# A change to a kernel

A Trainium2 kernel in raw Bass. Each change is traced through the code before it is run; then its result is given, and at the end why.

## The inputs

From the reference program:

~~~python
kernel_name = 'mk_hybrid_d1_jaxref_r4_37da21'
~~~

The reference program's inputs, by name, type and shape:

~~~text
L0_attn_a_x: float32 [2, 2048, 256]
L0_attn_a_Wqkv: float32 [256, 192]
L0_attn_a_Wout: float32 [64, 256]
L0_attn_a_bout: float32 [256]
L0_attn_b_Wq: float32 [256, 256]
L0_attn_b_bq: float32 [256]
L0_attn_b_Wk: float32 [256, 256]
L0_attn_b_bk: float32 [256]
L0_attn_b_Wv: float32 [256, 256]
L0_attn_b_bv: float32 [256]
L0_attn_b_Wo: float32 [256, 256]
L0_attn_b_bo: float32 [256]
L0_ffn_ln_gamma: float32 [256]
L0_ffn_ln_beta: float32 [256]
L0_ffn_abel_w: float32 [256, 256]
L0_ffn_abel_b: float32 [256]
L0_ffn_moe_gate_w: float32 [256, 8]
L0_ffn_moe_gate_b: float32 [8]
L0_ffn_ew1: float32 [8, 256, 512]
L0_ffn_eb1: float32 [8, 512]
L0_ffn_ew2: float32 [8, 512, 256]
L0_ffn_eb2: float32 [8, 256]
L0_ffn_gens: float32 [3, 256, 256]
L0_ffn_gc_w: float32 [512, 1]
L0_ffn_gc_b: float32 [1]
~~~

## The kernel

This version passes the check below. Parts that the changes do not touch are left out, as marked.

~~~python
from collections import namedtuple
from contextlib import ExitStack
import concourse.bass as bass
from concourse import mybir
F32, F32R, BF16, I32 = mybir.dt.float32, mybir.dt.float32r, mybir.dt.bfloat16, mybir.dt.int32
ACT, ALU, AX = mybir.ActivationFunctionType, mybir.AluOpType, mybir.AxisListType
P = 128
EPS = 1e-5
BANK = 512
LOWEST = -3.0e38
Stage = namedtuple("Stage", "sync gpsimd vector scalar tensor norm early_rows turn_rows statistics")
def build(nc, d, out):
    B, N, C = d["L0_attn_a_x"].shape
    HD = d["L0_attn_a_Wout"].shape[0]
    E, _, H = d["L0_ffn_ew1"].shape
    NROT = d["L0_ffn_gens"].shape[0]
    HEADS = 8
    DH = HD // HEADS
    T = B * N
    NT = T // P
    BT = N // P
    KC = C // P
    HC = H // P
    GT = BANK // P
    NG = NT // GT
    SLOTS = 2 * T // P + E - 1
    REGION = T + P
    CW = C + 2
    WORK = 7168
# ... lines 30 to 34 left out
    with ctx:
# ... lines 36 to 38 left out
        def sem(name):
            taken.append(nc.alloc_semaphore(name))
            return taken[-1]
# ... lines 42 to 58 left out
        ew2 = sb("ew2", [P, HC, E, C])
# ... lines 60 to 73 left out
        ident = sb("ident", [P, P])
# ... lines 75 to 91 left out
        work = sb("work", [P, WORK])
        bank = ctx.enter_context(nc.psum_tensor("bank", [P, 8, BANK], F32))
        xg = nc.dram_tensor("slots_in", (E * REGION + P, CW), F32).ap()
        yg = nc.dram_tensor("results", (2 * T + 2 * P * DUMPS, CW), F32).ap()
        low1 = nc.dram_tensor("low1", (E, P, KC * H), F32).ap()
        low2 = nc.dram_tensor("low2", (E, P, HC * C), F32).ap()
# ... lines 98 to 103 stand in the diff
                self.flat, self.at = flat, 0
            def take(self, *shape, dt=F32, rows=P):
                n = 1
                for s in shape:
                    n *= s
                w = n if dt in (F32, I32) else (n + 1) // 2
                v = self.flat[0:rows, self.at:self.at + w]
                self.at += w
                assert self.at <= self.flat.shape[1], self.at
                if dt != F32:
                    v = v.bitcast(dt)
                if len(shape) == 2:
                    v = v.rearrange("p (a b) -> p a b", a=shape[0])
                if len(shape) == 3:
                    v = v.rearrange("p (a b c) -> p a b c", a=shape[0], b=shape[1])
                return v
# ... lines 120 to 123 left out
        wqkv = flat(ab)[:, NT * C - KC * 3 * HD:].rearrange("p (c n) -> p c n", c=KC)
# ... lines 125 to 130 stand in the diff
            return bank[:, b:b + n, :].rearrange("p a b -> p (a b)")
        def copy(eng, o, i, scale=1.0):
            return eng.activation(o, i, ACT.Copy, scale=scale)
        def raised(eng, o, i):
            return eng.activation(o, i, ACT.Copy, bias=1.0)
        def weights():
            a = Arena(flat(xh))
# ... lines 138 to 170 left out
            w_small, w_ew, w_gens, w_proj = sem("w_small"), sem("w_ew"), sem("w_gens"), sem("w_proj")
            zero_ok, zeroed = sem("zero_ok"), sem("blank_tile")
            consts, iotas, order = sem("consts"), sem("iotas"), sem("pool_order")
            drift_ok, ew1_ps, ew1_ok, abw_ps, rows_ok = sem("drift"), sem("ew1_ps"), sem("ew1_centred"), sem("abw_ps"), sem("bias_rows")
            dve = sem("dve_order")
            g_mx, g_row, g_top, g_all, A_ok, AT_ps, AT_ok = sem("g_mx"), sem("g_row"), sem("g_top"), sem("g_all"), sem("A_ok"), sem("AT_ps"), sem("AT_ok")
            horner_ps, X_ok, s_ok = sem("horner_ps"), sem("X_ok"), sem("s_ok")
            A2_ps, A2_ok, A3_ps, A3_ok, A3T_ps, A3T_ok = (sem("A2_ps"), sem("A2_ok"), sem("A3_ps"), sem("A3_ok"),
                                                          sem("A3T_ps"), sem("A3T_ok"))
            poly_ok, b_ok = sem("poly_ok"), sem("b_ok")
            sq_T, ET_ok, sq_Y = sem("sq_T"), sem("ET_ok"), sem("sq_Y")
            rot_T, rot_TS, rot_Y, rot_ok = sem("rot_T"), sem("rot_TS"), sem("rot_Y"), sem("rot_ok")
            eb2_T, eb2_TS, eb2_Y = sem("eb2_T"), sem("eb2_TS"), sem("eb2_Y")
            at_ps, at_ok, vb_ok = sem("at_ps"), sem("at_ok"), sem("vb_ok")
            POLY = 4
# ... lines 186 to 189 left out
            with nc.Block() as block:
                @block.sync
                def _(sp):
# ... lines 193 to 211 left out
                    for q in range(4):
                        ts = slice(q * NT // 4, (q + 1) * NT // 4)
                        sp.dma_start(xs[:, ts, :], d["L0_attn_a_x"].rearrange("b (n p) c -> p (b n) c", p=P)[:, ts, :]
                                     ).then_inc(x_in, 16)
                    sp.dma_start(wqkv, d["L0_attn_a_Wqkv"].rearrange("(c p) n -> p c n", p=P)).then_inc(x_in, 16)
                    sp.dma_start(wout[:], d["L0_attn_a_Wout"]).then_inc(x_in, 16)
                    for b in range(B):
                        sp.dma_start(ctxm[HD:HD + 1, b, :], d["L0_attn_a_bout"].rearrange("(o n) -> o n", o=1)).then_inc(x_in, 16)
# ... lines 220 to 231 left out
                def _(pool):
# ... lines 233 to 246 left out
                    pool.iota(zi, pattern=[[0, 1]], base=2 * T + 2 * P * (DUMPS - 1), channel_multiplier=2).then_inc(iotas, 1)
                    pool.iota(ji, pattern=[[1, SLOTS]], base=0, channel_multiplier=0).then_inc(iotas, 1)
                    then(pool.memset(ident[:], 0.0))
                    select(ident[:], [[-1, P]], 0, 1, ALU.not_equal, 1.0).then_inc(consts, 1)
# ... lines 251 to 400 left out
                def _(pe):
# ... lines 402 to 415 left out
                    pe.transpose(bank[0:1, 7, 0:P], gmx, ident[:]).then_inc(g_row, 1)
# ... lines 417 to 436 left out
                    done = NROT * (POLY - 1)
                    s = pe.value_load(sqi[0:1, 0:1], min_val=1, max_val=24)
                    with pe.Fori(0, s) as i:
                        for m in range(NROT):
                            pe.wait_ge(X_ok, i * NROT + (done + m + 1))
# ... lines 442 to 445 left out
                    pe.wait_ge(X_ok, s * NROT + (done + NROT))
# ... lines 447 to 454 left out
                    pe.wait_ge(w_ew, 16 * (KC + HC))
# ... lines 456 to 489 left out
        def after(eng, semaphore, value):
            if not isinstance(value, int) or value >= 1:
                eng.wait_ge(semaphore, value)
        class Norm:
            def __init__(self, name, arena, ring=2):
# ... lines 495 to 501 left out
                self.stats_ok, self.sums_ok = sem(name + "_stats"), sem(name + "_sums")
                self.var_ok, self.arg_ok, self.root_ok = sem(name + "_var"), sem(name + "_arg"), sem(name + "_root")
            def statistics(self, v, n, tiles):
# ... lines 505 to 510 left out
                v.tensor_tensor(dif, st[:, :, 1], st[:, :, 4], ALU.subtract).then_inc(self.sums_ok, 1)
# ... lines 512 to 519 left out
            def roots(self, pool, n, many=1):
                u = n % self.ring
                at = slice(u * 2 * GT, (u + many) * 2 * GT)
                pool.wait_ge(self.arg_ok, 2 * (n + many))
                pool.tensor_tensor(self.roots_[:, at], self.args[:, at], mhalf[:, 0:1].to_broadcast([P, many * 2 * GT]), ALU.pow).then_inc(self.root_ok, 1)
        class Order:
            def __init__(self, name):
                self.semaphore, self.count = sem(name), 0
            def count_one(self, ins):
                self.count += 1
                ins.then_inc(self.semaphore, 1)
            def settle(self, eng):
                eng.wait_ge(self.semaphore, self.count)
# ... lines 533 to 538 left out
        either = route.take(2 * SLOTS)
# ... lines 540 to 542 left out
        def context():
# ... lines 544 to 552 left out
            nb_ok, ln_ok, lnT_ps, lnT_ok = sem("a_nb"), sem("a_ln"), sem("a_lnT_ps"), sem("a_lnT")
            kvq_ps, vq_ok, kmax_ok, ksh_ok = sem("a_kvq_ps"), sem("a_vq"), sem("a_kmax"), sem("a_kshift")
            kexp_ok, ksum_ok, k_ok, ctx_ps = sem("a_kexp"), sem("a_ksum"), sem("a_k"), sem("a_ctx_ps")
# ... lines 556 to 562 stand in the diff
            rest1 = [fa.take(KC, H) for _ in range(2)]
            rest2 = [fa.take(HH, C) for _ in range(4)]
            high1_ok, rest1_ok, ew1_ok, rest2_ok = sem("high1"), sem("rest1"), sem("ew1"), sem("rest2")
# ... lines 566 to 592 stand in the diff
                    pool.wait_ge(ones_ok, 1)
# ... lines 594 to 596 left out
                def _(v):
                    def rest_first(e):
                        v.wait_ge(high1_ok, KC * (e + 1))
                        after(v, st1[e % 2], 16 * (e // 2))
                        for c in range(KC):
                            v.tensor_tensor(rest1[e % 2][:, c], ew1[:, c, e, :], high1[e % 2][:, c], ALU.subtract).then_inc(rest1_ok, 1)
                    def rest_second(n):
                        e, hs = half(n)
                        v.wait_ge(fold_ok, n + 1)
                        after(v, st2[n % 4], 16 * (n // 4))
                        v.tensor_tensor(rest2[n % 4], bank[:, FY[n % 2], :].rearrange("p (h c) -> p h c", h=HH), ew2[:, hs, e, :],
                                        ALU.subtract).then_inc(rest2_ok, 1)
# ... lines 609 to 619 left out
                    v.wait_ge(x_in, 16 * 8)
# ... lines 621 to 627 stand in the diff
                            h, u = g - 1, (g - 1) % 2
# ... lines 629 to 635 left out
                            v.tensor_tensor(k4, kps, cols(kmax.rearrange("p (t h) -> p t h", t=GT), DH), ALU.subtract
# ... lines 637 to 639 left out
                            v.wait_ge(ksum_ok, 2 * h + 1)
# ... lines 641 to 647 stand in the diff
                        v.tensor_tensor(cm[b], bank[0:HD, 6, b * HD:(b + 1) * HD], hmask[:], ALU.mult).then_inc(cm_ok, 1)
                @block.scalar
                def _(act):
                    def turn(n):
                        act.wait_ge(fold_T, n + 1)
                        after(act, fold_Y, n - 1)
                        copy(act, ew2T[n % 2].rearrange("p c h -> p (c h)"), bank[:, 2, :]).then_inc(fold_TS, 1)
                    def high_first(e, o, signal):
                        for c in range(KC):
                            copy(act, f32r(o[:, c]), ew1[:, c, e, :]).then_inc(signal, 1)
                    def folded(n):
                        e, hs = half(n)
                        act.wait_ge(fold_Y, n + 1)
                        copy(act, f32r(ew2[:, hs, e, :]), bank[:, FY[n % 2], :].rearrange("p (h c) -> p h c", h=HH)).then_inc(fold_ok, 1)
                    for g in range(NG + 1):
                        if g < NG:
                            u = g % 2
# ... lines 665 to 675 stand in the diff
                            after(act, ctx_ps, h - 1)
                            copy(act, qT[0:HD, h * BANK:(h + 1) * BANK], bank[0:HD, 5, :]).then_inc(vq_ok, 1)
                            act.wait_ge(ksh_ok, h + 1)
# ... lines 679 to 686 stand in the diff
                    for b in range(B):
                        act.wait_ge(m_ps, b + 1)
                        copy(act, ctxm[0:HD, b, :], bank[0:HD, b, 0:C], HD ** -0.5).then_inc(m_ok, 1)
# ... lines 690 to 710 stand in the diff
                            pe.wait_ge(ln_ok, GT * (g + 1))
                            after(pe, lnT_ok, g)
                            for c in range(KC):
                                for t in range(GT):
# ... lines 715 to 721 stand in the diff
                            after(pe, ksh_ok, h)
# ... lines 723 to 727 left out
                            for c in range(KC):
                                last = pe.matmul(bank[0:HD, 5, :], wqkv[:, c, 0:HD], lnT[u][:, c, :],
# ... lines 730 to 737 stand in the diff
                            pe.wait_ge(k_ok, h + 1)
                            pe.wait_ge(vq_ok, 2 * (h + 1))
                            for t in range(GT):
                                last = pe.matmul(bank[0:HD, 6, b * HD:(b + 1) * HD], vs[u][:, t, :],
# ... lines 742 to 749 stand in the diff
        def mixture(r):
            at = T if r == 0 else T - 2 * KC * BANK
            xT = Arena(work[:, at:at + 2 * KC * BANK])
            xT = [xT.take(KC, BANK) for _ in range(2)]
            bias = Arena(work[:, at:at + E * C]).take(E, C)
            a = Arena(work[:, (T + 2 * KC * BANK if r == 0 else SMALL):WORK - ROUTE])
# ... lines 756 to 766 left out
            rt = Arena(work[:, 0:T if r == 0 else at])
            prod = rt.take(C, dt=BF16)
            ones, total = rt.take(NT), rt.take(E)
            done = rt.take(E, dt=I32)
            z, gate, shut = ([rt.take(GT) for _ in range(2)] for _ in range(3))
            zz, gw2 = ([rt.take(GT, 2) for _ in range(2)] for _ in range(2))
            BYP = GT - 1
            dg = Arena(work[:, T - 2 * 3 * BYP * P:T])
            assert rt.at <= T - 2 * 3 * BYP * P
            dg = [dg.take(3 * BYP, P) for _ in range(2)]
# ... lines 777 to 782 stand in the diff
            xr = [x.take(CW) for _ in range(RING)]
            xrT = [rows[:, u, :, 0:KC * P] for u in range(2)]
            hid = [x.take(H) for _ in range(2)]
            hidT = [rows[:, u, :, KC * P:] for u in range(2)]
            yr = [x.take(CW) for _ in range(RING)]
            junk = x.take(C)
# ... lines 789 to 799 stand in the diff
            run_ok, d_ok, ed_ok = s("run"), s("d"), s("ed")
            zab_ok = s("zab")
            lg_ps = s("logits_ps")
            tables_ok, padded, scat = s("tables"), s("padded"), s("scattered")
# ... lines 804 to 818 stand in the diff
                dg_ok, mix_ps, last_ok = s("diagonals"), s("mix_ps"), s("last_tile")
# ... lines 820 to 822 left out
            TURNS = (SLOTS - 1 - FIRST) // PASS
            HALF = GT // 2
            assert GT == 4
            TAIL = FIRST + TURNS * PASS
# ... lines 827 to 833 stand in the diff
                with eng.Fori(0, TURNS) as i:
                    run([(i * PASS + k, k % RING, i * ROUNDS + k // RING) for k in range(FIRST, FIRST + PASS)])
                run([(j, j % RING, j // RING) for j in range(TAIL, SLOTS)])
            def is_last(j):
                return isinstance(j, int) and j == SLOTS - 1
            def statistics(v, g):
                if r == 0:
                    for h in range(2):
                        v.wait_ge(att_ps, 2 * g + h + 1)
                        x2 = xs[:, g * GT + 2 * h:g * GT + 2 * h + 2, :].rearrange("p t c -> p (t c)")
                        v.tensor_tensor(x2, x2, bank[:, h, :], ALU.add).then_inc(x1_ok, 1)
                    v.wait_ge(x1_ok, 2 * (g + 1))
# ... lines 846 to 860 left out
            def vector(v):
# ... lines 862 to 871 left out
                def choose(g):
# ... lines 873 to 878 left out
                    v.tensor_scalar(xh[:, tiles(g), C + 1], i1, float(E), None, ALU.add).then_inc(rows_ok, 1)
# ... lines 880 to 882 left out
                    v.tensor_tensor(dtop[:, tiles(g)], m2, m1, ALU.subtract).then_inc(d_ok, 1)
# ... lines 884 to 897 left out
                def dense_gate(g):
                    v.wait_ge(gelu_ok, g + 1)
                    for t in range(g * GT, (g + 1) * GT):
# ... lines 901 to 906 stand in the diff
                if r == 0:
                    statistics(v, 0)
                    statistics(v, 1)
                    v.wait_ge(x_in, STORED)
# ... lines 911 to 915 left out
                for g in range(NG):
# ... lines 917 to 925 left out
                    if g >= 1:
# ... lines 927 to 932 stand in the diff
                v.tensor_copy(tails, ends).then_inc(tables_ok, 1)
# ... lines 934 to 936 left out
                then(v.tensor_tensor_scan(tincl, ones[:, 0:E], ntile, 0.0, ALU.mult, ALU.add))
                sx = cols(sidx[:], E - 1)
                then(v.tensor_tensor(cmpt, sx, tincl[:, 0:E - 1].unsqueeze(1).to_broadcast([P, SLOTS, E - 1]), ALU.is_ge))
                then(v.tensor_reduce(texpf, cmpt, AX.X, ALU.add))
                v.tensor_copy(texp, texpf).then_inc(tables_ok, 1)
                then(v.tensor_tensor(weight, cmpt, ntile[:, 0:E - 1].unsqueeze(1).to_broadcast([P, SLOTS, E - 1]), ALU.mult))
                then(v.tensor_reduce(row, weight, AX.X, ALU.add))
                then(v.tensor_tensor(row, sidx[:], row, ALU.subtract))
                then(v.tensor_scalar(tf, texpf, float(REGION), float(-E * REGION), ALU.mult, ALU.add))
                then(v.scalar_tensor_tensor(row, row, float(P), tf, ALU.mult, ALU.add))
                then(v.tensor_scalar(used, sidx[:], tincl[:, E - 1:E], None, ALU.is_lt))
# ... lines 948 to 964 stand in the diff
                    b = k % RING
                    after(v, y_st[b], 16 * turn)
# ... lines 967 to 992 stand in the diff
                        results_part(j - 1, (k - 1) % RING, turn if k >= 1 else turn - 1)
                        gate_part(j - 1, k - 1)
                    if not is_last(j):
                        route_back(j + 1, k + 1, turn + (k + 1) // RING)
# ... lines 997 to 1046 left out
            def gpsimd(pool):
# ... lines 1048 to 1060 left out
                pool.wait_ge(tables_ok, TROW)
                pool.wait_ge(padded, 16 * E)
                pool.wait_ge(scat, 16 * 2 * NT)
                def fetch(j):
                    at = pool.value_load(trow[0:1, j:j + 1], min_val=0, max_val=E * REGION)
                    pool.dma_start(xr[j % RING], xg[bass.ds(at, P), :]).then_inc(x_ld[j % RING], 16)
                for j in range(RING):
# ... lines 1068 to 1077 stand in the diff
                def spill(g):
                    sp.wait_ge(res_ok, GT * (g + 1))
# ... lines 1080 to 1082 left out
                def fetch_weights(e):
# ... lines 1084 to 1086 left out
                    sp.dma_start(low1_in[:, e].rearrange("p c h -> p (c h)"), low1[e]).then_inc(low_ld, 16)
                    sp.dma_start(low2_in[:, e].rearrange("p h c -> p (h c)"), low2[e]).then_inc(low_ld, 16)
                    if r == 1:
                        sp.dma_start(ew2[:, :, e, :], high2[e].rearrange("p (h c) -> p h c", h=HC)).then_inc(low_ld, 16)
                if r == 0:
# ... lines 1092 to 1114 stand in the diff
                for k in range(RING):
                    sp.wait_ge(y_st[k], 16 * len(range(k, SLOTS, RING)))
# ... lines 1117 to 1119 left out
                y = yg[0:2 * T, :].rearrange("(t p k) c -> p t (k c)", p=P, k=2)
# ... lines 1121 to 1124 left out
                if r == 1:
                    o = out.rearrange("b (n p) c -> p (b n) c", p=P)
                    for g in range(NG):
                        sp.wait_ge(x2_ok, 2 * (g + 1))
                        sp.wait_ge(last_ok, 3 * (g + 1))
# ... lines 1130 to 1135 stand in the diff
                        after(act, ab_ps, g - 1)
                        raised(act, xT[g % 2].rearrange("p c n -> p (c n)"), psum(2, 2)).then_inc(xT_ok, 1)
# ... lines 1138 to 1143 left out
                        copy(act, lg[g % 2], logits).then_inc(lg_ok, 1)
                    if g >= 1:
# ... lines 1146 to 1167 stand in the diff
                for g in range(NG) if r == 1 else ():
# ... lines 1169 to 1185 left out
            def tensor(pe):
                def attend(g):
                    after(pe, x1_ok, 2 * g)
                    for t in range(GT):
                        last = pe.matmul(bank[:, t // 2, (t % 2) * C:(t % 2 + 1) * C],
                                         qT[:, (g * GT + t) * P:(g * GT + t + 1) * P], ctxm[:, g * B // NG, :],
# ... lines 1192 to 1197 stand in the diff
                    return last
                def route(g):
                    pe.wait_ge(xT_ok, g + 1)
                    after(pe, lg_ok, g)
                    for t in range(GT):
                        last = times(logits[:, t, :], g, t, slice(C, C + E))
# ... lines 1204 to 1226 left out
                for g in range(NG + 1):
# ... lines 1228 to 1237 left out
                    if g >= 2:
# ... lines 1239 to 1244 stand in the diff
                pe.wait_ge(xT_ok, NG)
                pe.wait_ge(gelu_ok, NG)
# ... lines 1247 to 1253 stand in the diff
                                         min_val=0, max_val=E - 1)
                def split(o, rows, chunks, high, low, stop):
# ... lines 1256 to 1259 left out
                        last = pe.matmul(o, lo, f32r(high(c)), start=False, stop=(stop and c == chunks[-1]))
# ... lines 1261 to 1287 stand in the diff
                    return split(o, hidT[k % 2], some, lambda c: ew2[:, c, bass.ds(e, 1), :],
                                 lambda c: low2_in[:, bass.ds(e, 1), c, :], some[-1] == HC - 1)
                def down_second(j, k, e):
                    down_part(k, e, range(HC // 2, HC)).then_inc(dn_ps, 1)
# ... lines 1292 to 1328 left out
        def attention(after_it):
# ... lines 1330 to 1351 left out
            y_ld = [sem(f"b_results_loaded{k}") for k in range(3)]
            z_ok, ez_ok, gate_ok, x2_ok = sem("b_z"), sem("b_ez"), sem("b_gate"), sem("b_x2")
            nb_ok, ln_ok, lnT_ps = sem("b_nb"), sem("b_ln"), sem("b_lnT_ps")
            whigh_ok, wlow_ok = sem("b_whigh"), sem("b_wlow")
            khigh_ok, klow_ok, qhigh_ok, vhigh_ok, phigh_ok = (sem("b_khigh"), sem("b_klow"), sem("b_qhigh"), sem("b_vhigh"),
                                                               sem("b_phigh"))
            q_ps, v_ps, q_ok, v_ok = sem("b_q_ps"), sem("b_v_ps"), sem("b_q"), sem("b_v")
            sc_ps, max_ok, exp_ok = sem("b_sc_ps"), sem("b_max"), sem("b_exp")
            pT_ps, pT_ok, pv_ok, inv_ok, x3_ok = sem("b_pT_ps"), sem("b_pT"), sem("b_pv"), sem("b_inv"), sem("b_x3")
# ... lines 1361 to 1363 left out
            at = {x: k for k, x in enumerate(chunks)}
# ... lines 1365 to 1402 left out
            def vector(v):
# ... lines 1404 to 1425 left out
                def gather(g, half):
                    y, a = y_at[place(g)], ab_at[place(g)]
                    some = range(half * GT // 2, (half + 1) * GT // 2)
                    done = 3 * (GT * g + half * GT // 2)
# ... lines 1430 to 1627 left out
            def tensor(pe):
# ... lines 1629 to 1678 left out
                def turn(n, c):
                    k = at[n, c]
                    after(pe, pT_ok, k - 1)
                    for q in range(blocks(n, c)):
                        last = pe.transpose(bank[:, 4 + k % 2, q * P:(q + 1) * P],
                                            prob[n % 2][:, (c * GT + q) * P:(c * GT + q + 1) * P], ident[:])
                    last.then_inc(pT_ps, 1)
# ... lines 1686 to 1696 left out
                def weigh_row(n):
                    turned = n % BT // GT + 1
# ... lines 1699 to 1745 left out
        weights()
# ... lines 1747 to 1752 stand in the diff
            @block.sync
# ... lines 1754 to 1798 left out
~~~

## The check

Each version is built for the chip and then run in the instruction-level simulator with its race detector on. The run must end, and the outputs must be finite and agree with the reference within bounds. A version can fail by a data race, a semaphore race, a deadlock, NaN or inf, wrong values, a read of memory that it has not written, or a refusal by the build. The simulator fills memory that was never written with NaN and refuses most reads of bytes that still belong to an earlier tile. The race detector takes semaphore waits and drains, with what follows from them, as order. Queue order serves between TensorE's matmuls and transposes, except in the row-tile case below; on another engine it does not order a compute instruction's write after an earlier compute instruction's read, whatever the distance. It also counts as data races, when nothing orders them, two engines on one PSUM bank and 32-partition quadrant, reads included; two matmuls from different row tiles of one tiling mode into one bank and quadrant; and two Pool instructions in which different Q7 cores both read or both write the same 16 partitions, the cores being counted from each operand's start partition. A wait on an engine's compute instruction covers its earlier compute instructions. Most reads of SBUF or PSUM bytes last written under another tensor's name are refused, padding included.

## Change 1, to the kernel above

~~~diff
--- before.py
+++ after.py
@@ -98,6 +98,7 @@
         high2 = nc.dram_tensor("high2", (E, P, HC * C), F32).ap()
         xs_out = nc.dram_tensor("residual", (NG, P, GT * C), F32).ap()
         ab_out = nc.dram_tensor("dense", (NG, P, GT * C), F32).ap()
+        turning = nc.dram_tensor("rotation", (P, KC * C), F32).ap()
         x_in = sem("x_in")
         class Arena:
             def __init__(self, flat):
@@ -125,6 +126,23 @@
         R = flat(xh)[:, 0:KC * C].rearrange("p (c j) -> p c j", c=KC)
         def cols(view, bc):
             return view.unsqueeze(len(view.shape)).to_broadcast(list(view.shape) + [bc])
+        HH = HC // 2
+        FOLDS = E
+        def half(n):
+            return n // 2, slice(n % 2 * HH, (n % 2 + 1) * HH)
+        def turn_half(pe, n, b):
+            e, hs = half(n)
+            for c in range(KC):
+                for h in range(HH):
+                    last = pe.transpose(bank[:, b, (c * HH + h) * P:(c * HH + h + 1) * P],
+                                        ew2[:, hs.start + h, e, c * P:(c + 1) * P], ident[:])
+            return last
+        def fold_half(pe, b, turned, rotation):
+            for h in range(HH):
+                for c in range(KC):
+                    last = pe.matmul(bank[:, b, h * C:(h + 1) * C], turned[:, c, h * P:(h + 1) * P], rotation[:, c, :],
+                                     start=(c == 0), stop=(c == KC - 1))
+            return last
         def f32r(view):
             return view.bitcast(F32R)
         def psum(b, n=1):
@@ -556,7 +574,6 @@
             cm_ok, m_ps, ones_ok, m_ok = sem("a_cm"), sem("a_m_ps"), sem("a_ones"), sem("a_m")
             GB = NG // B
             fa = Arena(flat(xh)[:, KC * C:])
-            HH = HC // 2
             ew2T = [fa.take(KC, HH * P) for _ in range(2)]
             fold_T, fold_TS, fold_Y, fold_ok = sem("fold_T"), sem("fold_TS"), sem("fold_Y"), sem("fold_ok")
             high1 = [fa.take(KC, H) for _ in range(2)]
@@ -566,27 +583,25 @@
             st_high = sem("high2_stored")
             st1 = [sem(f"low1_stored{k}") for k in range(2)]
             st2 = [sem(f"low2_stored{k}") for k in range(4)]
-            half = lambda n: (n // 2, slice(n % 2 * HH, (n % 2 + 1) * HH))
             FY = (3, 7)
-            assert 2 * E == 2 * NG
+            assert FOLDS == NG
             with nc.Block() as block:
                 @block.sync
                 def _(sp):
-                    for n in range(2 * E):
-                        e, end = n // 2, n // 2 == E - 1
-                        if n % 2 == 0:
-                            sp.wait_ge(rest1_ok, KC * (e + 1))
-                            sp.dma_start(low1[e], rest1[e % 2].rearrange("p c h -> p (c h)")).then_inc(x_in if end else st1[e % 2], 16)
-                        sp.wait_ge(rest2_ok, n + 1)
-                        sp.dma_start(low2[e][:, n % 2 * HH * C:(n % 2 + 1) * HH * C], rest2[n % 4].rearrange("p h c -> p (h c)")
-                                     ).then_inc(x_in if end else st2[n % 4], 16)
-                        if n % 2:
-                            sp.dma_start(high2[e].rearrange("p (h c) -> p h c", h=HC), ew2[:, :, e, :]).then_inc(x_in if end else st_high, 16)
-                    sp.wait_ge(st_high, 16 * (E - 1))
+                    sp.dma_start(turning, R.rearrange("p c j -> p (c j)")).then_inc(st_high, 16)
+                    for e in range(E):
+                        sp.wait_ge(rest1_ok, KC * (e + 1))
+                        sp.dma_start(low1[e], rest1[e % 2].rearrange("p c h -> p (c h)")).then_inc(x_in if e == E - 1 else st1[e % 2], 16)
+                        sp.wait_ge(rest2_ok, e + 1)
+                        sp.dma_start(low2[e // 2][:, e % 2 * HH * C:(e % 2 + 1) * HH * C], rest2[e % 4].rearrange("p h c -> p (h c)")
+                                     ).then_inc(st2[e % 4], 16)
+                        if e % 2:
+                            sp.dma_start(high2[e // 2].rearrange("p (h c) -> p h c", h=HC), ew2[:, :, e // 2, :]).then_inc(st_high, 16)
+                    sp.wait_ge(st_high, 16 * (1 + FOLDS // 2))
                     for k in range(2):
                         sp.wait_ge(st1[k], 16 * len(range(k, E - 1, 2)))
                     for k in range(4):
-                        sp.wait_ge(st2[k], 16 * len(range(k, 2 * (E - 1), 4)))
+                        sp.wait_ge(st2[k], 16 * FOLDS // 4)
                 @block.gpsimd
                 def _(pool):
                     pool.memset(work[HD:HD + 1, 0:T], 1.0).then_inc(ones_ok, 1)
@@ -621,7 +636,7 @@
                     normalise(0)
                     for g in range(NG + 1):
                         if g >= 1:
-                            rest_second(2 * g - 2)
+                            rest_second(g - 1)
                         if g + 1 < NG:
                             normalise(g + 1)
                         if g >= 1:
@@ -641,7 +656,6 @@
                             v.reciprocal(ksum, ksum).then_inc(ksum_ok, 1)
                             v.wait_ge(ksum_ok, 2 * h + 2)
                             v.tensor_tensor(ks[u], ks[u], cols(ksum, DH), ALU.mult).then_inc(k_ok, 1)
-                            rest_second(2 * g - 1)
                             rest_first(g - 1)
                     v.wait_ge(ctx_ps, NG)
                     for b in range(B):
@@ -665,11 +679,9 @@
                             act.wait_ge(lnT_ps, g + 1)
                             after(act, kvq_ps, g - 1)
                             copy(act, lnT[u].rearrange("p c n -> p (c n)"), psum(0, 2)).then_inc(lnT_ok, 1)
-                            turn(2 * g)
+                            turn(g)
                             after(act, rest1_ok, KC * (g - 1))
                             high_first(g, high1[g % 2], high1_ok)
-                        if g >= 1:
-                            folded(2 * g - 1)
                         if g >= 1:
                             h, u = g - 1, (g - 1) % 2
                             act.wait_ge(kvq_ps, h + 1)
@@ -679,8 +691,7 @@
                             copy(act, vs[u], bank[:, 4, :].rearrange("p (t x) -> p t x", t=GT)[:, :, HD:2 * HD]).then_inc(vq_ok, 1)
                             act.activation(ks[u], ks[u], ACT.Exp).then_inc(kexp_ok, 1)
                         if g < NG:
-                            folded(2 * g)
-                            turn(2 * g + 1)
+                            folded(g)
                         if g >= 1:
                             act.wait_ge(rest1_ok, KC * g)
                             high_first(g - 1, ew1[:, :, g - 1, :], ew1_ok)
@@ -690,21 +701,12 @@
                 @block.tensor
                 def _(pe):
                     def turn(n):
-                        e, hs = half(n)
                         after(pe, fold_TS, n)
-                        for c in range(KC):
-                            for h in range(HH):
-                                last = pe.transpose(bank[:, 2, (c * HH + h) * P:(c * HH + h + 1) * P],
-                                                    ew2[:, hs.start + h, e, c * P:(c + 1) * P], ident[:])
-                        last.then_inc(fold_T, 1)
+                        turn_half(pe, n, 2).then_inc(fold_T, 1)
                     def fold(n):
                         pe.wait_ge(fold_TS, n + 1)
                         after(pe, rest2_ok, n - 1)
-                        for h in range(HH):
-                            for c in range(KC):
-                                last = pe.matmul(bank[:, FY[n % 2], h * C:(h + 1) * C], ew2T[n % 2][:, c, h * P:(h + 1) * P],
-                                                 R[:, c, :], start=(c == 0), stop=(c == KC - 1))
-                        last.then_inc(fold_Y, 1)
+                        fold_half(pe, FY[n % 2], ew2T[n % 2], R).then_inc(fold_Y, 1)
                     for g in range(NG + 2):
                         if g < NG:
                             u = g % 2
@@ -715,7 +717,7 @@
                                     last = pe.transpose(bank[:, c, t * P:(t + 1) * P], ln[u][:, t, c * P:(c + 1) * P],
                                                         ident[:])
                             last.then_inc(lnT_ps, 1)
-                            turn(2 * g)
+                            turn(g)
                         if 1 <= g <= NG:
                             h, u = g - 1, (g - 1) % 2
                             pe.wait_ge(lnT_ok, h + 1)
@@ -730,8 +732,7 @@
                                                  start=(c == 0), stop=(c == KC - 1))
                             last.then_inc(kvq_ps, 1)
                         if g < NG:
-                            fold(2 * g)
-                            turn(2 * g + 1)
+                            fold(g)
                         if g >= 2:
                             h, u = g - 2, (g - 2) % 2
                             b = h // GB
@@ -742,8 +743,6 @@
                                                  ks[u].rearrange("p (t h) e -> p t (h e)", t=GT)[:, t, :],
                                                  start=(h % GB == 0 and t == 0), stop=(h % GB == GB - 1 and t == GT - 1), skip_group_check=True)
                             last.then_inc(ctx_ps, 1)
-                        if g < NG:
-                            fold(2 * g + 1)
                     for b in range(B):
                         pe.wait_ge(cm_ok, b + 1)
                         pe.matmul(bank[0:HD, b, 0:C], cm[b], wout[:], start=True, stop=True).then_inc(m_ps, 1)
@@ -777,6 +776,10 @@
             ntile, tincl, ends = rt.take(E), rt.take(E), rt.take(E)
             cmpn, cmpt, weight = rt.take(E, NT), rt.take(SLOTS, E - 1), rt.take(SLOTS, E - 1)
             tf, row, used = rt.take(SLOTS), rt.take(SLOTS), rt.take(SLOTS)
+            late = Arena(work[:, T - 2304:T])
+            assert rt.at <= T - 2304 or r == 1
+            late_R, late_T = late.take(KC, C), late.take(KC, HH * P)
+            late_rest = [late.take(HH, C) for _ in range(2)]
             RING = 4
             x = Arena(flat(xh))
             x.take(2 * 2 * (KC + HC) * P)
@@ -789,11 +792,14 @@
             back = [x.take(1, dt=I32) for _ in range(RING)]
             spot = [x.take(1) for _ in range(RING)]
             assert RING == DUMPS
+            LATE_FOLDS = 2 * E - FOLDS if r == 0 else 0
             cb = Arena(flat(xh))
             res = [cb.take(GT, 2 * CW).rearrange("p t (k c) -> p t k c", k=2) for _ in range(RING)]
             s = lambda name: sem(f"m{r}_" + name)
             if r == 0:
                 att_ps, x1_ok = s("att_ps"), s("x1")
+                fold_T, fold_TS, fold_Y, fold_ok, rest_ok = s("fold_T"), s("fold_TS"), s("fold_Y"), s("fold"), s("fold_rest")
+                turning_ld, late_st = s("rotation_loaded"), s("folds_stored")
             nb_ok, xh_ok, res_ok = s("nb"), s("xh"), s("res")
             xT_ps, xT_ok, ab_ps, gelu_ok, lg_ok = s("xT_ps"), s("xT"), s("dense_ps"), s("gelu"), s("logits")
             cnt_ok, rank_ps, pos_ok, slot_ok, rows_ok = (s("cnt"), s("rank_ps"), s("pos"), s("slot"), s("rows"))
@@ -804,15 +810,17 @@
             TAILS, TEXP, TROW, DONE = range(1, 5)
             x_ld = [s(f"x_loaded{k}") for k in range(RING)]
             y_st = [s(f"y_scattered{k}") for k in range(RING)]
-            spot_ok, back_ok, zy_ok = s("spot"), s("back"), s("zy")
-            xrT_ps, xhigh_ok, xrT_ok, up_ps, hid_ok = s("xrT_ps"), s("xhigh"), s("xrT"), s("up_ps"), s("hid")
+            past = r * SLOTS
+            spot_ok, back_ok, zy_ok, y_ok = loop_sems["spot"], loop_sems["back"], loop_sems["zy"], loop_sems["y"]
+            xrT_ps, xhigh_ok, xrT_ok, up_ps, hid_ok = (loop_sems["xrT_ps"], loop_sems["xhigh"], loop_sems["xrT"], loop_sems["up_ps"],
+                                                       loop_sems["hid"])
+            hidT_ps, hhigh_ok, hidT_ok, dn_ps = loop_sems["hidT_ps"], loop_sems["hhigh"], loop_sems["hidT"], loop_sems["down_ps"]
             low_ld = s("weights_loaded")
             bias_ps, bias_ok = s("bias_ps"), s("bias")
             WEIGHTS = 48 if r == 1 else 32
             spilled = [s(f"spilled{k}") for k in range(4)]
             BACK = 32 * NG // 4
             RETURNED = ((xs, xs_out), (ab, ab_out)) if r == 1 else ((xs, xs_out),)
-            hidT_ps, hhigh_ok, hidT_ok, dn_ps, y_ok = s("hidT_ps"), s("hhigh"), s("hidT"), s("down_ps"), s("y")
             if r == 1:
                 y_ld = [(spilled[k], BACK + 32 * NG // 4) for k in range(RING)]
                 z_ok, ez_ok, gate_ok, x2_ok, o_st = s("z"), s("ez"), s("gate"), s("x2"), s("stored")
@@ -827,7 +835,10 @@
             ranks = bank[:, 7, 0:GT * E].rearrange("p (t e) -> p t e", t=GT)
             logits = bank[:, 6 if r == 0 else 1, 0:GT * E].rearrange("p (t e) -> p t e", t=GT)
             tiles = lambda g: slice(g * GT, (g + 1) * GT)
-            STORED = 16 * (8 + 4)
+            STORED = 16 * (8 + 1)
+            def since(eng, semaphore, value):
+                if not isinstance(value, int) or value >= 1:
+                    eng.wait_ge(semaphore, past + value)
             def over_tiles(eng, step=None, run=None):
                 run = run or (lambda tiles: [step(*t) for t in tiles])
                 run([(j, j % RING, j // RING) for j in range(FIRST)])
@@ -901,6 +912,12 @@
                         after(v, zab_ok, t)
                         v.scalar_tensor_tensor(prod, ab[:, t, :], 1.0, gcw[:, 1, :], ALU.mult, ALU.mult,
                                                accum_out=zab[:, t:t + 1]).then_inc(zab_ok, 1)
+                def rest_late(n):
+                    e, hs = half(FOLDS + n)
+                    v.wait_ge(fold_ok, n + 1)
+                    after(v, late_st, 16 * (n - 1) + 16 * ((n - 1) // 2))
+                    v.tensor_tensor(late_rest[n % 2], bank[:, 1, :].rearrange("p (h c) -> p h c", h=HH), ew2[:, hs, e, :],
+                                    ALU.subtract).then_inc(rest_ok, 1)
                 LATE = {NG // 2: (0,), NG // 2 + 1: (1,), NG // 2 + 2: (2, 3)}
                 assert NG == 8
                 then(v.memset(run[0], 0.0))
@@ -927,6 +944,8 @@
                         locate(g)
                     for h in LATE.get(g, ()):
                         dense_gate(h)
+                    if r == 0 and g == NG - 1:
+                        rest_late(0)
                 v.wait_ge(rank_ps, NG + 1)
                 then(v.tensor_copy(total, bank[:, 6, 0:E]))
                 then(v.tensor_tensor(ends, total, ebase[:], ALU.add))
@@ -948,17 +967,21 @@
                 then(v.tensor_tensor(row, row, used, ALU.mult))
                 then(v.tensor_scalar(row, row, float(E * REGION), None, ALU.add))
                 v.tensor_copy(trow, row).then_inc(tables_ok, 1)
-                v.tensor_scalar(done, tincl, 1.0, None, ALU.max).then_inc(tables_ok, 1)
+                v.tensor_scalar(done, tincl, 1.0, float(past), ALU.max, ALU.add).then_inc(tables_ok, 1)
                 v.wait_ge(ed_ok, 1)
                 then(v.tensor_scalar(wts[:, :, 0], dtop, 1.0, None, ALU.add))
                 then(v.reciprocal(wts[:, :, 0], wts[:, :, 0]))
                 then(v.tensor_tensor(wts[:, :, 1], dtop, wts[:, :, 0], ALU.mult))
                 for g in range(NG // 2, NG):
                     dense_gate(g)
+                    if r == 0:
+                        rest_late(1 + g - NG // 2)
+                for n in range(1 + NG // 2, LATE_FOLDS):
+                    rest_late(n)
                 v.wait_ge(zab_ok, NT)
                 def copy_x(j, k, turn):
-                    v.wait_ge(xhigh_ok, j + 1)
-                    after(v, up_ps, j - 1)
+                    v.wait_ge(xhigh_ok, past + j + 1)
+                    since(v, up_ps, j - 1)
                     q = xrT[k % 2]
                     v.scalar_tensor_tensor(f32r(q[:, 1]), bank[:, k % 2, 0:C], 1.0, q[:, 0], ALU.add, ALU.subtract).then_inc(xrT_ok, 1)
                 def route_back(j, k, turn):
@@ -967,26 +990,26 @@
                     e = texpf[:, j:j + 1] if isinstance(j, int) else texpf[:, bass.ds(j, 1)]
                     v.scalar_tensor_tensor(spot[b], xr[b][:, C + 1:], -2.0 * P * b, xr[b][:, C:C + 1], ALU.max, ALU.add
                                            ).then_inc(spot_ok, 1)
-                    v.wait_ge(spot_ok, j + 1)
+                    v.wait_ge(spot_ok, past + j + 1)
                     v.scalar_tensor_tensor(back[b], xr[b][:, C + 1:], e, spot[b], ALU.not_equal, ALU.add
                                            ).then_inc(back_ok, 1)
                 def results_part(j, k, turn):
                     e = v.value_load(texp[0:1, j:j + 1] if isinstance(j, int) else texp[0:1, bass.ds(j, 1)],
                                      min_val=0, max_val=E - 1)
-                    v.wait_ge(dn_ps, j + 1)
+                    v.wait_ge(dn_ps, past + j + 1)
                     after(v, y_st[k], 16 * turn)
                     v.tensor_tensor(yr[k][:, 0:C], bank[:, 6 + k % 2, 0:C], bias[:, bass.ds(e, 1), :], ALU.add).then_inc(y_ok, 1)
                 def gate_part(j, k):
-                    v.wait_ge(y_ok, j + 1)
-                    after(v, zy_ok, j)
+                    v.wait_ge(y_ok, past + j + 1)
+                    since(v, zy_ok, j)
                     y = yr[k % RING]
                     v.scalar_tensor_tensor(junk, y[:, 0:C], 1.0, gcw[:, 0, :], ALU.mult, ALU.mult,
                                            accum_out=y[:, C:C + 1]).then_inc(zy_ok, 1)
                 def step(j, k, turn):
                     if not is_last(j):
                         copy_x(j + 1, k + 1, turn)
-                    v.wait_ge(hhigh_ok, j + 1)
-                    after(v, dn_ps, j - 1)
+                    v.wait_ge(hhigh_ok, past + j + 1)
+                    since(v, dn_ps, j - 1)
                     q = hidT[k % 2]
                     v.tensor_tensor(f32r(q[:, 1]), bank[:, 4 + k % 2, :], q[:, 0], ALU.subtract).then_inc(hidT_ok, 1)
                     if not isinstance(j, int) or j >= 1:
@@ -1068,10 +1091,10 @@
                     fetch(j)
                 for j in range(SLOTS):
                     if j + RING < SLOTS:
-                        pool.wait_ge(back_ok, j + 1)
+                        pool.wait_ge(back_ok, past + j + 1)
                         fetch(j + RING)
-                    pool.wait_ge(zy_ok, j + 1)
-                    pool.wait_ge(back_ok, j + 1)
+                    pool.wait_ge(zy_ok, past + j + 1)
+                    pool.wait_ge(back_ok, past + j + 1)
                     pool.indirect_dma_start(out=yg, out_offset=bass.IndirectOffsetOnAxis(ap=back[j % RING], axis=0),
                                             in_=yr[j % RING], in_offset=None).then_inc(y_st[j % RING], 16)
             def sync(sp):
@@ -1092,23 +1115,38 @@
                     sp.wait_ge(x_in, STORED)
                 assert E == NG
                 EARLY = 2
+                def store_fold(n):
+                    e, hs = half(FOLDS + n)
+                    sp.wait_ge(rest_ok, n + 1)
+                    sp.dma_start(low2[e][:, hs.start * C:hs.stop * C], late_rest[n % 2].rearrange("p h c -> p (h c)")).then_inc(late_st, 16)
+                    if n % 2:
+                        sp.dma_start(high2[e].rearrange("p (h c) -> p h c", h=HC), ew2[:, :, e, :]).then_inc(late_st, 16)
                 for g in range(NG):
+                    if r == 0 and g == NG // 2 + 1:
+                        sp.wait_ge(att_ps, NG)
+                        sp.dma_start(late_R.rearrange("p c j -> p (c j)"), turning).then_inc(turning_ld, 16)
                     spill(g)
                     if 0 <= g - 3 < EARLY:
                         fetch_weights(g - 3)
+                if r == 0:
+                    store_fold(0)
                 sp.wait_ge(tables_ok, TAILS)
                 for e in range(E):
                     at = sp.value_load(tails[0:1, e:e + 1], min_val=e * REGION, max_val=e * REGION + T)
                     sp.dma_start(xg[bass.ds(at, P), :], zero[:]).then_inc(padded, 16)
+                for n in range(1, LATE_FOLDS):
+                    store_fold(n)
                 sp.wait_ge(x_ld[RING - 1], 16)
+                if r == 0:
+                    sp.wait_ge(late_st, 16 * (LATE_FOLDS + LATE_FOLDS // 2))
                 for e in range(EARLY, E):
                     fetch_weights(e)
                 sp.wait_ge(tables_ok, DONE)
                 for g in range(NG):
                     if g < E - 1:
-                        sp.wait_ge(dn_ps, sp.value_load(done[0:1, g:g + 1], min_val=1, max_val=SLOTS))
+                        sp.wait_ge(dn_ps, sp.value_load(done[0:1, g:g + 1], min_val=past + 1, max_val=past + SLOTS))
                     else:
-                        sp.wait_ge(dn_ps, SLOTS)
+                        sp.wait_ge(dn_ps, past + SLOTS)
                     sp.wait_ge(spilled[g % 4], BACK + 16 * len(RETURNED) * (g // 4))
                     for o, i in RETURNED:
                         sp.dma_start(o[:, tiles(g), :].rearrange("p t c -> p (t c)"), i[g]).then_inc(spilled[g % 4], 16)
@@ -1130,6 +1168,14 @@
                         sp.dma_start(o[:, tiles(g), :], xs[:, tiles(g), :]).then_inc(o_st, 16)
                     sp.wait_ge(o_st, 16 * NG)
             def scalar(act):
+                def turned_late(n):
+                    act.wait_ge(fold_T, n + 1)
+                    after(act, fold_Y, n)
+                    copy(act, late_T.rearrange("p c h -> p (c h)"), bank[:, 0, :]).then_inc(fold_TS, 1)
+                def folded_late(n):
+                    e, hs = half(FOLDS + n)
+                    act.wait_ge(fold_Y, n + 1)
+                    copy(act, f32r(ew2[:, hs, e, :]), bank[:, 1, :].rearrange("p (h c) -> p h c", h=HH)).then_inc(fold_ok, 1)
                 for g in range(NG + 1):
                     if g < NG:
                         act.wait_ge(xT_ps, g + 1)
@@ -1146,22 +1192,28 @@
                         act.wait_ge(ab_ps, g)
                         act.activation(ab[:, tiles(g - 1), :].rearrange("p t c -> p (t c)"), psum(4, 2), ACT.Gelu
                                        ).then_inc(gelu_ok, 1)
+                    if r == 0 and g == NG:
+                        turned_late(0)
+                        folded_late(0)
                 act.wait_ge(d_ok, NG)
                 act.activation(dtop, dtop, ACT.Exp).then_inc(ed_ok, 1)
                 act.wait_ge(bias_ps, 1)
                 copy(act, bias.rearrange("p e c -> p (e c)"), psum(2, 4)).then_inc(bias_ok, 1)
+                for n in range(1, LATE_FOLDS):
+                    turned_late(n)
+                    folded_late(n)
                 def high_x(j, k):
-                    act.wait_ge(xrT_ps, j + 1)
-                    after(act, up_ps, j - 1)
+                    act.wait_ge(xrT_ps, past + j + 1)
+                    since(act, up_ps, j - 1)
                     raised(act, f32r(xrT[k % 2][:, 0]), bank[:, k % 2, 0:C]).then_inc(xhigh_ok, 1)
                 def step(j, k, turn):
-                    act.wait_ge(up_ps, j + 1)
-                    after(act, hidT_ps, j - 1)
+                    act.wait_ge(up_ps, past + j + 1)
+                    since(act, hidT_ps, j - 1)
                     act.activation(hid[k % 2], bank[:, 2 + k % 2, :], ACT.Gelu).then_inc(hid_ok, 1)
                     if not is_last(j):
                         high_x(j + 1, k + 1)
-                    act.wait_ge(hidT_ps, j + 1)
-                    after(act, dn_ps, j - 1)
+                    act.wait_ge(hidT_ps, past + j + 1)
+                    since(act, dn_ps, j - 1)
                     copy(act, f32r(hidT[k % 2][:, 0]), bank[:, 4 + k % 2, :]).then_inc(hhigh_ok, 1)
                 high_x(0, 0)
                 over_tiles(act, step)
@@ -1192,6 +1244,13 @@
                                          start=True, stop=True)
                         if t % HALF == HALF - 1:
                             last.then_inc(att_ps, 1)
+                def turn_late(n):
+                    after(pe, fold_TS, n)
+                    turn_half(pe, FOLDS + n, 0).then_inc(fold_T, 1)
+                def fold_late(n):
+                    pe.wait_ge(fold_TS, n + 1)
+                    after(pe, rest_ok, n)
+                    fold_half(pe, 1, late_T, late_R).then_inc(fold_Y, 1)
                 def times(o, g, t, some):
                     for c in range(KC):
                         last = pe.matmul(o, xT[g % 2][:, c, t * P:(t + 1) * P], abw[:, c, some], start=(c == 0), stop=(c == KC - 1))
@@ -1239,6 +1298,12 @@
                         rank(g - 1)
                     if g == 1:
                         dense(0)
+                if r == 0:
+                    pe.wait_ge(x1_ok, 2 * NG)
+                    pe.wait_ge(turning_ld, 16)
+                    turn_late(0)
+                    fold_late(0)
+                    turn_late(1)
                 pe.wait_ge(run_ok, NG)
                 pe.wait_ge(lg_ok, NG)
                 pe.matmul(bank[:, 6, 0:E], onesb[:], run[NG % 2], start=True, stop=True).then_inc(rank_ps, 1)
@@ -1247,7 +1312,13 @@
                 for e in range(E):
                     last = pe.matmul(bank[:, 2 + e // 2, e % 2 * C:(e % 2 + 1) * C], sel[:, e, :], eb2p[:], start=True, stop=True)
                 last.then_inc(bias_ps, 1)
+                for n in range(1, LATE_FOLDS):
+                    fold_late(n)
+                    if n + 1 < LATE_FOLDS:
+                        turn_late(n + 1)
                 pe.wait_ge(bias_ok, 1)
+                if r == 0:
+                    pe.wait_ge(fold_ok, LATE_FOLDS)
                 pe.wait_ge(tables_ok, TEXP)
                 def expert(j):
                     return pe.value_load(texp[0:1, j:j + 1] if isinstance(j, int) else texp[0:1, bass.ds(j, 1)],
@@ -1261,27 +1332,27 @@
                     return last
                 def turn_x(j, k, turn):
                     pe.wait_ge(x_ld[k % RING], turn * 16 + 16)
-                    after(pe, xrT_ok, j - 1)
+                    since(pe, xrT_ok, j - 1)
                     for c in range(KC):
                         last = pe.transpose(bank[:, k % 2, c * P:(c + 1) * P], xr[k % RING][:, c * P:(c + 1) * P], ident[:])
                     last.then_inc(xrT_ps, 1)
                 def up(j, k, e, load):
                     pe.wait_ge(low_ld, e * WEIGHTS + WEIGHTS)
-                    pe.wait_ge(xrT_ok, j + 1)
-                    after(pe, hid_ok, j - 1)
+                    pe.wait_ge(xrT_ok, past + j + 1)
+                    since(pe, hid_ok, j - 1)
                     o = bank[:, 2 + k % 2, :]
                     split(o, xrT[k % 2], range(KC), lambda c: ew1[:, c, bass.ds(e, 1), :], lambda c: low1_in[:, bass.ds(e, 1), c, :], True
                           ).then_inc(up_ps, 1)
                     return [expert(t) for t in load]
                 def turn_h(j, k):
-                    pe.wait_ge(hid_ok, j + 1)
-                    after(pe, hidT_ok, j - 1)
+                    pe.wait_ge(hid_ok, past + j + 1)
+                    since(pe, hidT_ok, j - 1)
                     for c in range(HC):
                         last = pe.transpose(bank[:, 4 + k % 2, c * P:(c + 1) * P], hid[k % 2][:, c * P:(c + 1) * P], ident[:])
                     last.then_inc(hidT_ps, 1)
                 def down_first(j, k, e):
-                    pe.wait_ge(hidT_ok, j + 1)
-                    after(pe, y_ok, j - 1)
+                    pe.wait_ge(hidT_ok, past + j + 1)
+                    since(pe, y_ok, j - 1)
                     down_part(k, e, range(HC // 2))
                 def down_part(k, e, some):
                     o = bank[:, 6 + k % 2, 0:C]
@@ -1747,6 +1818,8 @@
         context()
         release(1)
         order = Order("v_order")
+        loop_sems = {x: sem("loop_" + x) for x in ("spot", "back", "zy", "y", "xrT_ps", "xhigh", "xrT", "up_ps", "hid", "hidT_ps", "hhigh",
+                                                   "hidT", "down_ps")}
         first, last = mixture(0), mixture(1)
         middle = attention(last)
         with nc.Block() as block:
~~~

### Trace

1. Hunks in order.
   - DRAM `turning` and `FOLDS = E` are added, and `half`, `turn_half` and `fold_half` are hoisted.
   - `context()` does 8 folds instead of 16. This touches `st_high`, `st1`, `st2`, `x_in`, PSUM banks 2, 3 and 7, and `ew2` of experts 0..3.
   - `mixture` gains `late_R`, `late_T` and `late_rest` in `work[:, T-2304:T]`. It also gains `fold_*`, `rest_ok`, `turning_ld` and `late_st`.
   - Thirteen loop semaphores are shared by both mixtures, with offset `past` and `since`; `done` gets `+past`.
   - `STORED` becomes 16*9.
   - Vector gets `rest_late`, sync gets `store_fold`, scalar gets `turned_late` and `folded_late`, and tensor gets `turn_late` and `fold_late` on banks 0 and 1.
   - `loop_sems` is allocated after `release(1)`.

2. Sizes. `assert NG == 8` and `assert E == NG` give E = 8, NT = 32, T = 4096, SLOTS = 71. With KC = 2, HC = 4, C = 256 and HH = 2, one half fold is 512 columns, a full bank. These agree with `psum(0, 2)` and `bank[:, 2, :]`.

3. Context counts.
   - Stores on `st2[k]`: e = k and k+4, so 32 each, as waited by `16 * FOLDS // 4`.
   - `st_high`: the `turning` store plus e = 1, 3, 5, 7 makes 5, and `16 * (1 + FOLDS // 2)` is 80.
   - `x_in`: 8 loads plus `low1[7]` makes 9, matching `STORED`.
   - `st1`: e = 0, 2, 4, 6 and 1, 3, 5, against `len(range(k, 7, 2))` = 4 and 3. All agree.

4. Context reuse.
   - `fold(n)` overwrites `FY[n % 2]` after `rest2_ok >= n-1`, which covers `rest_second(n-2)`.
   - `ew2T[n % 2]` is rewritten after `fold_Y >= n-1`.
   - `rest2[n % 4]` at n = 4 waits `st2[0] >= 16`, and only the e = 0 store can have been issued on `st2[0]` by then, because e = 4 needs this very write.

   Could the loop stall? At g = 5 Vector waits `fold_ok` 5, from Scalar's `folded(4)` in its trip 4, from PE `fold(4)` in trip 4, which needs `rest2_ok` 3. The chain descends, so no cycle appears.

5. `late_R` against `qT`. It covers work columns 1792..2303. `attend(3)` reads columns 1536..2047 and `attend(4)` reads 2048..2559. `att_ps` rises twice per group, so `sp.wait_ge(att_ps, NG)` = 8 covers only groups 0..3. Is `attend(4)` still reading? The DMA is issued at g = 5, after `spill(4)` waited `res_ok >= 20`. Group 4's routed rows come from the residual that `statistics(4)` builds after `att_ps` 10. The exact `res_ok` producer is left out, but its data depends on `attend(4)`, so this closes on dependence.

6. Other late buffers. The `rt` takes sum to 128+32+8+8+24+32+24+256+497+497+213 = 1719 columns, below 1792. `late_T` is first written after `fold_T` 1, which follows `pe.wait_ge(x1_ok, 2 * NG)`, so every attend is over. `late_rest` ends at column 3840. `late_R` is read after `turning_ld` 16. `dg` shares the area, but its semaphore is made only for r = 1.

7. Late fold handshakes. `turn_late(n)` reuses bank 0 after `fold_TS >= n`. `turned_late(n)` rewrites `late_T` after `fold_Y >= n`. `fold_late(n)` rewrites bank 1 after `rest_ok >= n`, and `rest_late` itself waits `fold_ok`, so both readers are covered. Scalar writes `ew2` after `fold_Y >= n+1`, past the transposes that read it. For n = 0 and n = 7 the counts run 1 and 8, matching `fold_ok, LATE_FOLDS`.

8. Bank 1 entering the slot loop. PE waits `fold_ok` 8 but not `rest_ok` 8, while `rest_late(7)` reads bank 1 after `fold_ok` 8. Would `turn_x(1, ...)` write bank 1 too soon? Its `since(pe, xrT_ok, 0)` waits nothing. If `up(0)` precedes it, `xrT_ok` 1 comes from Vector after `rest_late(7)` and gives order. The PE loop order is left out, so this stays open.

9. Deadlock in the new part. Sync's `store_fold(0)` needs Vector's `rest_late(0)`, which needs Scalar's g = NG trip and PE past its loop. Scalar then needs `d_ok` 8 and `bias_ps`. PE's bias matmuls need `run_ok`, `lg_ok`, `xT_ok` and `gelu_ok`, all from before. `fold_late(1)` needs `turned_late(1)`, after the bias copy. The printed lines show no cycle.

10. Shared loop semaphores. For r = 1, `past` = 71: `wait_ge(up_ps, 72)` is met by the first r = 1 slot only. `done` becomes max(tincl, 1)+71, within `min_val=past + 1, max_val=past + SLOTS`. `since` skips j = 0 and 1 as before. The printed waits agree.

11. `late_st`, incremented by every store. `store_fold(0)` adds 16; `store_fold(1)` adds 16 for `low2` and 16 for `high2`; and so on, 12 DMAs and 192 in all. The final wait, `16 * (LATE_FOLDS + LATE_FOLDS // 2)` = 192, is a total and sound. The intermediate waits are `after(v, late_st, 16 * (n - 1) + 16 * ((n - 1) // 2))`.
    - n = 2: 16, meaning store 0 has left `late_rest[0]`.
    - n = 3: 48, meaning stores 0, 1 and high 1.
    - n = 7: 96+48 = 144.

    The arithmetic is right. Can other increments meet them?

12. Following n = 2. Vector's `rest_late(1)` raises `rest_ok` to 2. Sync then issues `store_fold(1)`: two DMAs onto `late_st`. Between `store_fold(0)` and this, Sync waits `tables_ok` and `rest_ok` but never `late_st`. Vector comes to `late_st >= 16` with up to three DMAs in flight on that semaphore. The Trainium skill (DMA: Bandwidth & Descriptors) says that each engine posts its own +1, that completion is not FIFO per issuing queue, and that with two DMAs in flight on one semaphore a threshold can pass before the earlier one landed.

13. Does something else order store 0 before store 1's increments? The `padded` DMAs in between use another semaphore and are not waited for by Sync there. Vector's waits before `rest_late(2)` are `ed_ok`, `gelu_ok`, `zab_ok` and `fold_ok`, none of them about stores. So the 16 can come from a mixture, and `late_rest[0]` may be rewritten while store 0 reads it. At n = 3 the same holds with store 2 beside stores 0, 1 and high 1.

14. Comparison inside the kernel. `rest2` uses one semaphore per slot (`st2[n % 4]`), as do `x_ld` and `y_st`, and before each return load Sync waits on `spilled[g % 4]`. `late_rest` has two slots but one `late_st`, with the `high2` store mixed in. `low_ld` is also waited at partial counts, but the start of `fetch_weights` is left out and settles nothing.

15. Weighing. The `late_st` waits at n = 2..7 can be met by increments of stores other than those counted, and no printed line separates them. That does not need a lucky schedule, since the missing order is in the code. The bank 1 question in step 8 is later and only possible. The buffers, counts and handshakes elsewhere close. The expected first failure is a semaphore race on `late_st`, with a data race on `late_rest` as its consequence.

Verdict before the run: it fails with a semaphore race (chance of passing: 24 in 100).

### Result

The version failed with a semaphore race.

~~~text
SemaphoreRace: DVE (I-6261) waits for semaphore $128 m0_folds_stored >= 16, which can be met by SP (I-1677) (incremented it to 16) and also by SP (I-1793) (incremented it to 48): on hardware the wait may pass after either.
~~~

## Trying a fix

Steps 12 and 13 found this: DVE's wait for `m0_folds_stored` >= 16 is the one in `rest_late(2)`, and SP's increments to 16 and 48 come from stores sharing `late_st`. A repair needs one semaphore per `late_rest` slot, each wait counting everything issued on it.

~~~diff
--- before.py
+++ after.py
@@ -800,5 +800,5 @@
                 att_ps, x1_ok = s("att_ps"), s("x1")
                 fold_T, fold_TS, fold_Y, fold_ok, rest_ok = s("fold_T"), s("fold_TS"), s("fold_Y"), s("fold"), s("fold_rest")
-                turning_ld, late_st = s("rotation_loaded"), s("folds_stored")
+                turning_ld, late_st = s("rotation_loaded"), [s(f"folds_stored{k}") for k in range(2)]
             nb_ok, xh_ok, res_ok = s("nb"), s("xh"), s("res")
             xT_ps, xT_ok, ab_ps, gelu_ok, lg_ok = s("xT_ps"), s("xT"), s("dense_ps"), s("gelu"), s("logits")
@@ -916,5 +916,5 @@
                     e, hs = half(FOLDS + n)
                     v.wait_ge(fold_ok, n + 1)
-                    after(v, late_st, 16 * (n - 1) + 16 * ((n - 1) // 2))
+                    after(v, late_st[n % 2], 16 * (1 + n % 2) * (n // 2))
                     v.tensor_tensor(late_rest[n % 2], bank[:, 1, :].rearrange("p (h c) -> p h c", h=HH), ew2[:, hs, e, :],
                                     ALU.subtract).then_inc(rest_ok, 1)
@@ -1119,7 +1119,7 @@
                     e, hs = half(FOLDS + n)
                     sp.wait_ge(rest_ok, n + 1)
-                    sp.dma_start(low2[e][:, hs.start * C:hs.stop * C], late_rest[n % 2].rearrange("p h c -> p (h c)")).then_inc(late_st, 16)
+                    sp.dma_start(low2[e][:, hs.start * C:hs.stop * C], late_rest[n % 2].rearrange("p h c -> p (h c)")).then_inc(late_st[n % 2], 16)
                     if n % 2:
-                        sp.dma_start(high2[e].rearrange("p (h c) -> p h c", h=HC), ew2[:, :, e, :]).then_inc(late_st, 16)
+                        sp.dma_start(high2[e].rearrange("p (h c) -> p h c", h=HC), ew2[:, :, e, :]).then_inc(late_st[1], 16)
                 for g in range(NG):
                     if r == 0 and g == NG // 2 + 1:
@@ -1139,5 +1139,6 @@
                 sp.wait_ge(x_ld[RING - 1], 16)
                 if r == 0:
-                    sp.wait_ge(late_st, 16 * (LATE_FOLDS + LATE_FOLDS // 2))
+                    for k in range(2):
+                        sp.wait_ge(late_st[k], 16 * (1 + k) * (LATE_FOLDS // 2))
                 for e in range(EARLY, E):
                     fetch_weights(e)
~~~

Slot 0 gets 16 per even store, slot 1 gets 32 per odd pair; the next store on a slot needs the `rest_late` that waited, so no later increment can help. Totals are 64 and 128. One more semaphore is taken, but sharing thirteen loop semaphores freed more than the late folds added. The open risk is bank 1 in step 8: PE waits `fold_ok`, not `rest_ok`, before the slots. Chance of passing: 72 in 100.

The patched version passed the check.

The pass confirms the split: per-slot counts 16 to 48 on `late_st[0]`, 32 to 96 on `late_st[1]`, totals 64 and 128. It cures the fault and gives up no part of the change; odd `rest_late` calls still wait for `high2` stores that never read `late_rest`. The try says that a repair needs one semaphore per slot; that is too strict. One `late_st` would also do if Sync waited for the full count issued so far before each `store_fold`, since every later increment would then be ordered after the counted ones. The forecast's bank 1 risk, left by unprinted PE code, did not show in the simulator. The patched version was not run on a chip.

## Why change 1 failed

The rule, from the Trainium skill's DMA page: with two DMAs in flight on one semaphore, a partial count does not say which landed. On a chip, Vector could overwrite `late_rest[0]` while store 0 still reads it, leaving wrong bytes in `low2`; not run there. Before the change all the folds ran in `context()`, with `st2[n % 4]` per `rest2` slot and `high2` stores on `st_high`, waited only at its total; the last expert's stores went on `x_in`.

The trace in hindsight. Steps 11 to 13 decided it: the thresholds were right as sums, but nothing separated the stores that shared `late_st`. Recounted, 16, 48 and 144 for n = 2, 3, 7 and the total 192 hold. One detail of step 10 is false: `since` skips j = 0 and 1 where its value is j - 1, but `since(v, zy_ok, j)` in `gate_part` skips j = 0 alone; nothing rests on it. Step 13's list of Vector's waits is incomplete: it leaves out the printed `v.wait_ge(rank_ps, NG + 1)` and the waits on `tables_ok`'s neighbours made through `then`. None of them concerns a store, so its conclusion holds. Step 5 rested on the unprinted producer of `res_ok`, and step 8 left bank 1 open because the PE slot loop is unprinted. The patched version keeps both arrangements, and no race is reported on them in the simulator; that settles nothing about the chip. Steps 4 and 9, finding no stall, agree with the pass.

To carry over. When a change stores from a small ring of buffers, check each wait on a partial count for increments that it does not count. Such an increment is safe if it is ordered after the wait, or after the increments that the wait counted. One semaphore per slot gives the first kind of order where refilling the slot follows the wait; a wait by the issuing engine for the earlier stores gives the second.
